# A change to a kernel

A Trainium2 kernel in Tile. Each change is traced through the code before it is run; then its result is given, and at the end why.

## The inputs

From the reference program:

~~~python
kernel_name = 'mk_adj_preln_d4_adj_128_38d3dd'
~~~

The reference program's inputs, by name, type and shape:

~~~text
x: float32 [64, 256, 128]
adj: float32 [256, 256]
L0_gnn_b_lin: float32 [256]
L0_gnn_a: float32 [256]
L1_gnn_Wi: float32 [128, 128]
L1_gnn_bi: float32 [128]
L1_gnn_We: float32 [256, 1]
L1_gnn_be: float32 [1]
L1_gnn_Wn: float32 [256, 128]
L1_gnn_bn: float32 [128]
L1_gnn_Wm: float32 [256, 128]
L1_gnn_bm: float32 [128]
L2_gnn_q: float32 [128, 128]
L2_gnn_k: float32 [128, 128]
L2_gnn_v: float32 [128, 128]
L3_gnn_w3_w: float32 [128, 256]
L3_gnn_w3_b: float32 [128]
L3_gnn_u3_w: float32 [128, 128]
L3_gnn_u3_b: float32 [128]
L3_gnn_w4_w: float32 [128, 256]
L3_gnn_w4_b: float32 [128]
L3_gnn_w5_w: float32 [128, 256]
L3_gnn_w5_b: float32 [128]
L3_gnn_u5_w: float32 [128, 128]
L3_gnn_u5_b: float32 [128]
~~~

## The kernel

This version passes the check below.

~~~python
from contextlib import ExitStack
import concourse.bass as bass
import concourse.tile as tile
from concourse import mybir
from concourse.masks import make_identity
from concourse._compat import with_exitstack
F32 = mybir.dt.float32
AF = mybir.ActivationFunctionType
ALU = mybir.AluOpType
AX = mybir.AxisListType
P = 128
N = 256
NB = 2
W = NB * N
G = 2 * NB
LN_EPS = 1e-5
FLT_MAX = 3.4028234663852886e38
STEPS = 5
INV_SQRT_D = 1.0 / (128.0 ** 0.5)
AFTER_PE = 3
def flat(t):
    return t.rearrange("p a b -> p (a b)")
class Load:
    TILES = {"dve": 1132, "act": 1604, "pool": 1800}
    def __init__(self):
        self.dve = 0.0
        self.act = 0.0
        self.pool = 0.0
    def take(self):
        e = min(self.TILES, key=lambda k: getattr(self, k) + self.TILES[k])
        setattr(self, e, getattr(self, e) + self.TILES[e])
        return e
@with_exitstack
def kernel_body(ctx: ExitStack, tc: tile.TileContext, ins: dict, out: bass.AP):
    nc = tc.nc
    x = ins["x"]
    adj = ins["adj"]
    n_groups = x.shape[0] // NB
    const = ctx.enter_context(tc.tile_pool(name="const", bufs=1))
    ps_a = ctx.enter_context(tc.tile_pool(name="ps_a", bufs=1, space=bass.MemoryType.PSUM))
    ps_b = ctx.enter_context(tc.tile_pool(name="ps_b", bufs=2, space=bass.MemoryType.PSUM))
    ps_h = ctx.enter_context(tc.tile_pool(name="ps_h", bufs=1, space=bass.MemoryType.PSUM))
    ps_s2 = ctx.enter_context(tc.tile_pool(name="ps_s2", bufs=2, space=bass.MemoryType.PSUM))
    ps_e = ctx.enter_context(tc.tile_pool(name="ps_e", bufs=2, space=bass.MemoryType.PSUM))
    def psum(shape, name):
        return ps_b.tile(shape, F32, tag="ps_b", name=name)
    def psum_a(shape, name):
        return ps_a.tile(shape, F32, tag="ps_a", name=name)
    def psum_h(shape, name):
        return ps_h.tile(shape, F32, tag="ps_h", name=name)
    ident = const.tile([P, P], F32, name="ident")
    make_identity(nc, ident)
    ones = const.tile([P, P], F32, name="ones")
    nc.gpsimd.memset(ones, 1.0)
    neg_half = const.tile([P, 2 * NB], F32, name="neg_half")
    nc.gpsimd.memset(neg_half, -0.5)
    def column(name, queue):
        v = ins[name]
        t = const.tile([P, v.shape[0] // P], F32, name="c_" + name)
        queue.dma_start(out=t, in_=v.rearrange("(c p) -> p c", p=P))
        return t
    adj_n = const.tile([P, 2, N], F32, name="adj_n")
    nc.sync.dma_start(out=adj_n, in_=adj.rearrange("(c p) m -> p c m", p=P))
    a_col = column("L0_gnn_a", nc.scalar)
    blin = column("L0_gnn_b_lin", nc.scalar)
    wi = const.tile([P, P], F32, name="wi")
    nc.sync.dma_start(out=wi, in_=ins["L1_gnn_Wi"])
    we = const.tile([P, 2], F32, name="we")
    nc.scalar.dma_start(out=we, in_=ins["L1_gnn_We"].rearrange("(c p) o -> p (c o)", p=P))
    wn1 = const.tile([P, P + 1], F32, name="wn1")
    nc.sync.dma_start(out=wn1[:, 0:P], in_=ins["L1_gnn_Wn"][0:P, :])
    wn2 = const.tile([P, P], F32, name="wn2")
    nc.sync.dma_start(out=wn2, in_=ins["L1_gnn_Wn"][P : 2 * P, :])
    wm = const.tile([P, 2, P], F32, name="wm")
    nc.sync.dma_start(out=wm, in_=ins["L1_gnn_Wm"].rearrange("(c p) o -> p c o", p=P))
    bi = column("L1_gnn_bi", nc.scalar)
    bn = column("L1_gnn_bn", nc.scalar)
    bm_bc = const.tile([P, P], F32, name="bm_bc")
    nc.scalar.dma_start(out=bm_bc, in_=ins["L1_gnn_bm"].partition_broadcast(P))
    be_bc = const.tile([P, 1], F32, name="be_bc")
    nc.scalar.dma_start(out=be_bc, in_=ins["L1_gnn_be"].partition_broadcast(P))
    vw = const.tile([P, P], F32, name="vw")
    nc.sync.dma_start(out=vw, in_=ins["L2_gnn_v"])
    biases = {k: column("L3_gnn_" + k, nc.scalar) for k in ("w3_b", "u3_b", "w4_b", "w5_b", "u5_b")}
    with tc.tile_pool(name="setup", bufs=2) as setup:
        adj_t = const.tile([P, 2, N], F32, name="adj_t")
        t_ps = psum([P, 2, N], "adj_t_ps")
        for mc in range(2):
            for c in range(2):
                nc.tensor.transpose(
                    t_ps[:, mc, bass.ts(c, P)], adj_n[:, c, bass.ts(mc, P)], ident
                )
        nc.vector.tensor_copy(adj_t, t_ps)
        mask_h = const.tile([P, 2, N], F32, name="mask_h")
        zero_h = setup.tile([P, 2, N], F32, name="zero_h")
        nc.vector.tensor_scalar(zero_h, adj_t, 0.0, 0.5 * 0.005, ALU.is_equal, ALU.mult)
        nc.vector.scalar_tensor_tensor(mask_h, adj_t, 0.5, zero_h, ALU.mult, ALU.add)
        a_win = const.tile([P, 2, 63], F32, name="a_win")
        nc.vector.memset(a_win, 0.0)
        a_rep = setup.tile([P, 2, P], F32, name="a_rep")
        nc.vector.memset(a_rep, 0.2)
        for c in range(2):
            nc.vector.tensor_scalar(
                a_win[:, c, 31:32], a_col[:, c : c + 1], 0.8, None, ALU.mult
            )
            nc.vector.tensor_scalar(
                a_rep[:, c, :], a_rep[:, c, :], a_col[:, c : c + 1], None, ALU.mult
            )
        v2_ps = psum([P, P], "v2_ps")
        for c in range(2):
            nc.tensor.matmul(
                v2_ps, lhsT=adj_n[:, c, P : 2 * P], rhs=a_rep[:, c, :],
                start=(c == 0), stop=(c == 1),
            )
        v2_rep = const.tile([P, P], F32, name="v2_rep")
        nc.vector.tensor_copy(v2_rep, v2_ps)
        wt_rep = const.tile([P, P], F32, name="wt_rep")
        nc.vector.memset(wt_rep, 1.0)
        nc.vector.tensor_scalar(wt_rep, wt_rep, we[:, 1:2], None, ALU.mult)
        nc.vector.tensor_copy(wn1[:, P : P + 1], we[:, 0:1])
        be_h = const.tile([P, 1], F32, name="be_h")
        nc.vector.tensor_scalar(be_h, be_bc, 0.5, None, ALU.mult)
        def load_t(name):
            t = setup.tile(list(ins[name].shape), F32, tag="raw", name="raw_" + name, bufs=4)
            nc.sync.dma_start(out=t, in_=ins[name])
            return t
        def transposed(src, name, scale=None):
            tp = psum([P, P], name + "_ps")
            nc.tensor.transpose(tp, src, ident)
            t = const.tile([P, P], F32, name=name)
            if scale is None:
                nc.vector.tensor_copy(t, tp)
            else:
                nc.vector.tensor_scalar(t, tp, scale, None, ALU.mult)
            return t
        q_t = transposed(load_t("L2_gnn_q"), "q_t")
        k_t = transposed(load_t("L2_gnn_k"), "k_t")
        qk_ps = psum([P, P], "qk_ps")
        nc.tensor.matmul(qk_ps, lhsT=q_t, rhs=k_t, start=True, stop=True)
        qk = const.tile([P, P], F32, name="qk")
        nc.vector.tensor_copy(qk, qk_ps)
        ws = {}
        for k in ("w3_w", "w4_w", "w5_w"):
            raw = load_t("L3_gnn_" + k)
            s = setup.tile([P, P], F32, tag="wsum", name="sum_" + k)
            nc.vector.tensor_tensor(s, raw[:, 0:P], raw[:, P : 2 * P], ALU.add)
            ws[k] = transposed(s, "t_" + k)
        u3_t = transposed(load_t("L3_gnn_u3_w"), "u3_t")
        u5_th = transposed(load_t("L3_gnn_u5_w"), "u5_th", 0.5)
        w34_t = const.tile([P, P], F32, name="w34_t")
        nc.vector.tensor_tensor(w34_t, ws["w3_w"], ws["w4_w"], ALU.subtract)
        def bias_sum(a, b, scale, name):
            t = const.tile([P, 1], F32, name=name)
            nc.vector.tensor_tensor(t, biases[a], biases[b], ALU.add)
            if scale != 1.0:
                nc.vector.tensor_scalar(t, t, scale, None, ALU.mult)
            return t
        bz = bias_sum("w3_b", "u3_b", 0.5, "bz")
        br = bias_sum("w4_b", "u3_b", 0.5, "br")
        bh = bias_sum("w5_b", "u5_b", 1.0, "bh")
    rp = ctx.enter_context(tc.tile_pool(name="relu", bufs=8))
    ap = ctx.enter_context(tc.tile_pool(name="act0", bufs=2))
    bp = ctx.enter_context(tc.tile_pool(name="act", bufs=1))
    sp = ctx.enter_context(tc.tile_pool(name="small", bufs=4))
    x_g = x.rearrange("(g b) (c p) f -> g p (b c) f", b=NB, p=P)
    out_g = out.rearrange("(g b) (c p) f -> g p (b c) f", b=NB, p=P)
    load = Load()
    def dve(n, fast=False):
        load.dve += 130 + n * 0.521 if fast else 100 + n * 1.042
        return nc.vector
    def act(n):
        load.act += 190 + n * 0.833
        return nc.scalar
    def ln_relu(pool, xt, tag, ln):
        st = sp.tile([P, G, 6], F32, tag=tag + "_st", name="bst", bufs=2)
        mv = sp.tile([P, G, 2], F32, tag=tag + "_mv", name="bmv", bufs=2)
        for g in range(G):
            dve(P).bn_stats(st[:, g, :], xt[:, g, :])
            if g & 1 or pool is ap:
                yield 1
        for g in range(G):
            dve(6).bn_aggr(mv[:, g, :], st[:, g, :])
        ve = sp.tile([P, G], F32, tag=tag + "_ve", name="bve", bufs=2)
        dve(G).tensor_scalar(ve, mv[:, :, 1], LN_EPS, None, ALU.add)
        h = pool.tile([P, G, P], F32, tag=ln, name=tag, bufs=3 if pool is ap else 1)
        dve(W).tensor_tensor(h, xt, mv[:, :, 0:1].to_broadcast([P, G, P]), ALU.subtract)
        yield 3
        rstd = sp.tile([P, G], F32, tag=tag + "_rs", name="brs", bufs=2)
        load.pool += 1300
        nc.gpsimd.tensor_tensor(rstd, ve, neg_half, ALU.pow)
        yield 2
        dve(W).scalar_tensor_tensor(
            h, h, 0.0, rstd.unsqueeze(2).to_broadcast([P, G, P]), ALU.max, ALU.mult
        )
        yield 1
        return h
    def mm(out, lhsT, rhs, **flags):
        for c in range(4):
            nc.tensor.matmul(
                out[bass.ts(c, 32), :], lhsT=lhsT[:, bass.ts(c, 32)], rhs=rhs, **flags
            )
    def tr(out, src):
        mm(out, lhsT=src, rhs=ident, start=True, stop=True)
    def transpose_blocks(pool, src, tag, space):
        tp = space([P, G, P], tag + "_ps")
        for g in range(G):
            tr(tp[:, g, :], src[:, g, :])
        yield AFTER_PE
        t = pool.tile([P, G, P], F32, tag=tag, name=tag)
        act(W).copy(t, tp)
        yield 1
        return t
    def load_x(g):
        xt = ap.tile([P, G, P], F32, tag="xt", name="xt", bufs=5)
        nc.sync.dma_start(out=xt, in_=x_g[g])
        return xt
    def head(xt, to):
        h = yield from ln_relu(ap, xt, "h0", "h0")
        h_t = yield from transpose_blocks(ap, h, "h0t", psum_h)
        s1 = ap.tile([P, 2, W], F32, tag="s1", name="s1")
        s1n = ap.tile([P, 2, W], F32, tag="s1n", name="s1n")
        for ec in range(2):
            p = psum_h([P, W], "s1_ps")
            mm(
                p, lhsT=adj_t[:, 0, bass.ts(ec, P)], rhs=flat(h_t), start=True, stop=True
            )
            yield AFTER_PE
            dve(W).tensor_scalar(s1[:, ec, :], p, blin[:, ec : ec + 1], None, ALU.add)
            dve(W, True).tensor_scalar(s1n[:, ec, :], s1[:, ec, :], -1.0, None, ALU.mult)
            yield 1
        to.update(h=h, h_t=h_t, s1=s1, s1n=s1n)
    def senders(b, of, to):
        p = ps_s2.tile([P, 2, N], F32, tag="s2_ps", name="s2_ps")
        for ec in range(2):
            mm(
                p[:, ec, :], lhsT=adj_t[:, 1, bass.ts(ec, P)],
                rhs=flat(of["h_t"][:, 2 * b : 2 * b + 2, :]), start=True, stop=True,
            )
        yield AFTER_PE
        s2 = ap.tile([P, 2, N], F32, tag="s2", name="s2")
        act(W).copy(s2, p)
        to.update(s2_ps=p, s2=s2)
        yield 1
    def pairs(b, of, snd, to):
        s1, s1n, h_t, s2, s2_ps = of["s1"], of["s1n"], of["h_t"], snd["s2"], snd["s2_ps"]
        s1n_v = s1n[:, :, bass.ts(b, N)].rearrange("p c (k g t) -> p c g k t", k=2, g=4)
        e_ps = ps_e.tile([P, 2, N], F32, tag="e", name="e_ps")
        mm(flat(e_ps), lhsT=ident, rhs=flat(adj_n), start=True, stop=False)
        for ic in range(2):
            mm(
                e_ps[:, ic, :], lhsT=v2_rep, rhs=flat(h_t[:, 2 * b : 2 * b + 2, :]),
                start=False, stop=False,
            )
        for t in range(32):
            for ec in range(2):
                r = rp.tile([P, 4, 2, N], F32, tag="r", name="r")
                for g2 in range(2):
                    who = load.take()
                    if who == "dve":
                        nc.vector.tensor_tensor(
                            r[:, 2 * g2 : 2 * g2 + 2, :, :],
                            s2_ps[:, ec : ec + 1, :].unsqueeze(1).to_broadcast([P, 2, 2, N]),
                            s1n_v[:, ec, 2 * g2 : 2 * g2 + 2, :, t : t + 1].to_broadcast(
                                [P, 2, 2, N]
                            ),
                            ALU.max,
                        )
                        continue
                    for g in (2 * g2, 2 * g2 + 1):
                        for ic in range(2):
                            i = b * N + ic * P + 32 * g + t
                            if who == "act":
                                nc.scalar.activation(
                                    r[:, g, ic, :], s2[:, ec, :], AF.Relu, bias=s1[:, ec, i : i + 1]
                                )
                            else:
                                nc.gpsimd.tensor_scalar(
                                    r[:, g, ic, :], s2[:, ec, :], FLT_MAX, s1n[:, ec, i : i + 1],
                                    ALU.min, ALU.max,
                                )
                for g in range(4):
                    nc.tensor.matmul(
                        e_ps[bass.ts(g, 32), :, :].rearrange("p a b -> p (a b)"),
                        lhsT=a_win[:, ec, 31 - t : 63 - t], rhs=flat(r[:, g, :, :]),
                        start=False, stop=(t == 31 and ec == 1),
                    )
                yield
        to["e_ps"] = e_ps
    def softmax0(b, of, e_ps, xt, x1):
        h = of["h"]
        nmax = sp.tile([P, 2], F32, tag="nmax", name="nmax")
        dve(W).tensor_reduce(nmax, e_ps, AX.X, ALU.max, negate=True)
        yield 1
        pm = ap.tile([P, 2, N], F32, tag="pm", name="pm")
        rs = sp.tile([P, 2], F32, tag="rs", name="rs")
        for ic in range(2):
            act(N + 60).activation(
                pm[:, ic, :], e_ps[:, ic, :], AF.Exp, bias=nmax[:, ic : ic + 1],
                accum_out=rs[:, ic : ic + 1],
            )
            yield 1
        rh = sp.tile([P, 2], F32, tag="rh", name="rh")
        dve(2).tensor_scalar(rh, rs, 2.0, None, ALU.mult)
        dve(2).reciprocal(rh, rh)
        pt_ps = psum_h([P, 2, N], "pt_ps")
        for jc in range(2):
            for ic in range(2):
                tr(
                    pt_ps[:, jc, bass.ts(ic, P)], pm[:, ic, bass.ts(jc, P)]
                )
        yield AFTER_PE
        pt = ap.tile([P, 2, N], F32, tag="pt", name="pt")
        dve(W).tensor_copy(pt, pt_ps)
        yield 1
        o_ps = psum_h([P, 2, P], "o0_ps")
        sg = ap.tile([P, 2, P], F32, tag="sg", name="sg")
        for ic in range(2):
            for jc in range(2):
                mm(
                    o_ps[:, ic, :], lhsT=pt[:, jc, bass.ts(ic, P)], rhs=h[:, b * 2 + jc, :],
                    start=(jc == 0), stop=(jc == 1),
                )
        yield AFTER_PE
        for ic in range(2):
            act(P).activation(sg[:, ic, :], o_ps[:, ic, :], AF.Tanh, scale=rh[:, ic : ic + 1])
        yield 1
        dve(N, True).tensor_scalar(sg, sg, 0.5, 0.5, ALU.mult, ALU.add)
        dve(N).tensor_tensor(x1[:, bass.ts(b, 2), :], xt[:, bass.ts(b, 2), :], sg, ALU.add)
        yield 1
    def elu(p, bias, tag):
        mn = bp.tile([P, W], F32, tag="elu_m", name="elu_m")
        dve(W).tensor_scalar(mn, p, bias, 0.0, ALU.add, ALU.min)
        yield 1
        rl = bp.tile([P, W], F32, tag="elu_r", name="elu_r")
        act(W).activation(rl, p, AF.Relu, bias=bias)
        ex = bp.tile([P, W], F32, tag="elu_e", name="elu_e")
        act(W).activation(ex, mn, AF.Exp)
        yield 1
        o = bp.tile([P, W], F32, tag=tag, name=tag)
        dve(W).scalar_tensor_tensor(o, ex, -1.0, rl, ALU.add, ALU.add)
        yield 1
        return o
    def layer1(x1):
        h = yield from ln_relu(bp, x1, "h1", "h")
        h_t = yield from transpose_blocks(bp, h, "h_t", psum_a)
        xh_ps = psum_a([P, W], "xh_ps")
        mm(xh_ps, lhsT=wi, rhs=flat(h_t), start=True, stop=True)
        yield AFTER_PE
        xh_t = yield from elu(xh_ps, bi, "xh_t")
        y = bp.tile([P, G, P], F32, tag="y1", name="y1")
        a_src = sp.tile([P, G], F32, tag="a_src", name="a_src")
        for b in range(NB):
            y_ps = psum_a([P, 2, P + 1], "y1_ps")
            for c in range(2):
                mm(
                    y_ps[:, c, :], lhsT=xh_t[:, bass.ts(2 * b + c, P)], rhs=wn1,
                    start=True, stop=True,
                )
            yield AFTER_PE
            dve(2).tensor_scalar(
                a_src[:, bass.ts(b, 2)], y_ps[:, :, P], 0.5, be_h, ALU.mult, ALU.add
            )
            act(N).copy(y[:, bass.ts(b, 2), :], y_ps[:, :, 0:P])
            yield 1
        tgt_ps = psum_a([P, W], "tgt_ps")
        mm(tgt_ps, lhsT=wt_rep, rhs=xh_t, start=True, stop=True)
        x1b = bp.tile([P, G, P], F32, tag="x1b", name="x1b")
        dve(W).tensor_tensor(x1b, x1, bm_bc.unsqueeze(1).to_broadcast([P, G, P]), ALU.add)
        yield AFTER_PE
        ths, e_ts = [], []
        for b in range(NB):
            th = bp.tile([P, 2, N], F32, tag="th", name="th", bufs=2)
            for jc in range(2):
                act(N).activation(
                    th[:, jc, :], tgt_ps[:, bass.ts(b, N)], AF.Tanh,
                    bias=a_src[:, 2 * b + jc : 2 * b + jc + 1], scale=0.5,
                )
            ths.append(th)
        yield 1
        for b in range(NB):
            e_t = bp.tile([P, 2, N], F32, tag="e_t", name="e_t", bufs=2)
            dve(W).scalar_tensor_tensor(e_t, ths[b], 1.0, mask_h, ALU.add, ALU.mult)
            e_ts.append(e_t)
        yield 1
        rsum_ps = psum_a([P, W], "rsum_ps")
        for b in range(NB):
            for jc in range(2):
                mm(
                    rsum_ps[:, bass.ts(b, N)], lhsT=ones, rhs=e_ts[b][:, jc, :],
                    start=(jc == 0), stop=(jc == 1),
                )
        yield AFTER_PE
        self_t = bp.tile([P, W], F32, tag="elu_m", name="self_t")
        dve(W).tensor_tensor(self_t, rsum_ps, xh_t, ALU.mult)
        yield 1
        rc_ps = psum_a([P, W], "rc_ps")
        for b in range(NB):
            for jc in range(2):
                mm(
                    rc_ps[:, bass.ts(b, N)], lhsT=y[:, b * 2 + jc, :], rhs=e_ts[b][:, jc, :],
                    start=(b == 0 and jc == 0), stop=False, skip_group_check=True,
                )
        mm(rc_ps, lhsT=wn2, rhs=self_t, start=False, stop=True, skip_group_check=True)
        yield AFTER_PE
        rc_t = yield from elu(rc_ps, bn, "rc_t")
        o1_ps = psum_a([P, G, P], "o1_ps")
        for g in range(G):
            mm(
                o1_ps[:, g, :], lhsT=rc_t[:, bass.ts(g, P)], rhs=wm[:, 0, :], start=True, stop=False
            )
            mm(
                o1_ps[:, g, :], lhsT=xh_t[:, bass.ts(g, P)], rhs=wm[:, 1, :], start=False, stop=True
            )
        yield AFTER_PE
        x2 = bp.tile([P, G, P], F32, tag="x2", name="x2")
        dve(W).tensor_tensor(x2, o1_ps, x1b, ALU.add)
        yield 1
        return x2
    def layer2(x2):
        h = yield from ln_relu(bp, x2, "h2", "h")
        h_t = yield from transpose_blocks(bp, h, "h_t", psum_a)
        g_ps = psum_a([P, W], "g_ps")
        mm(g_ps, lhsT=qk, rhs=flat(h_t), start=True, stop=True)
        yield AFTER_PE
        g_t = bp.tile([P, W], F32, tag="g_t", name="g_t")
        act(W).copy(g_t, g_ps)
        yield 1
        hv_ps = psum_a([P, G, P], "hv_ps")
        for g in range(G):
            mm(hv_ps[:, g, :], lhsT=h_t[:, g, :], rhs=vw, start=True, stop=True)
        yield AFTER_PE
        hv = bp.tile([P, G, P + 1], F32, tag="hv", name="hv")
        nc.gpsimd.memset(hv[:, :, P : P + 1], 1.0)
        dve(W).tensor_copy(hv[:, :, 0:P], hv_ps)
        yield 1
        x3 = bp.tile([P, G, P], F32, tag="x3", name="x3", bufs=2)
        pms = []
        for b in range(NB):
            s_ps = psum_a([P, 2, N], "s2_ps")
            for mc in range(2):
                mm(
                    s_ps[:, mc, :], lhsT=h_t[:, b * 2 + mc, :], rhs=g_t[:, bass.ts(b, N)],
                    start=True, stop=True,
                )
            yield AFTER_PE
            tn = bp.tile([P, 2, N], F32, tag="th", name="tn", bufs=2)
            act(W).activation(tn, s_ps, AF.Tanh, scale=INV_SQRT_D / 8.0)
            act(W).activation(tn, tn, AF.Exp, scale=8.0)
            yield 1
            pm = bp.tile([P, 2, N], F32, tag="e_t", name="pm2", bufs=2)
            dve(W).tensor_tensor(pm, tn, adj_t, ALU.mult)
            pms.append(pm)
        for b in range(NB):
            o_ps = psum_a([P, 2, P + 1], "o2_ps")
            for c in range(2):
                for mc in range(2):
                    mm(
                        o_ps[:, c, :], lhsT=pms[b][:, mc, bass.ts(c, P)], rhs=hv[:, b * 2 + mc, :],
                        start=(mc == 0), stop=(mc == 1),
                    )
            yield AFTER_PE
            rv = sp.tile([P, 2], F32, tag="rv", name="rv")
            dve(2).reciprocal(rv, o_ps[:, :, P])
            for c in range(2):
                dve(P + 60).scalar_tensor_tensor(
                    x3[:, b * 2 + c, :], o_ps[:, c, 0:P], rv[:, c : c + 1],
                    x2[:, b * 2 + c, :], ALU.mult, ALU.add,
                )
            yield 1
        return x3
    def layer3(x3, hn, h_t):
        hf = flat(h_t)
        for step in range(STEPS):
            m_ps = psum([P, W], "m_ps")
            for b in range(NB):
                for mc in range(2):
                    mm(
                        m_ps[:, bass.ts(b, N)], lhsT=hn[:, b * 2 + mc, :], rhs=adj_t[:, mc, :],
                        start=(mc == 0), stop=(mc == 1),
                    )
            g_ps = psum([P, W], "gate_ps")
            mm(g_ps, lhsT=u3_t, rhs=hf, start=True, stop=False)
            yield AFTER_PE
            m_t = bp.tile([P, W], F32, tag="m_t", name="m_t")
            act(W).copy(m_t, m_ps)
            yield 1
            mm(g_ps, lhsT=ws["w4_w"], rhs=m_t, start=False, stop=True)
            hv_ps = psum([P, W], "hv3_ps")
            mm(hv_ps, lhsT=ws["w5_w"], rhs=m_t, start=True, stop=False)
            yield AFTER_PE
            t_r = bp.tile([P, W], F32, tag="t_r", name="t_r")
            act(W).activation(t_r, g_ps, AF.Tanh, bias=br, scale=0.5)
            yield 1
            rh2 = bp.tile([P, W], F32, tag="rh2", name="rh2")
            dve(W).scalar_tensor_tensor(rh2, t_r, 1.0, hf, ALU.add, ALU.mult)
            yield 1
            mm(
                g_ps, lhsT=w34_t, rhs=m_t, start=False, stop=True, skip_group_check=True
            )
            mm(hv_ps, lhsT=u5_th, rhs=rh2, start=False, stop=True)
            yield AFTER_PE
            t_z = bp.tile([P, W], F32, tag="t_z", name="t_z")
            act(W).activation(t_z, g_ps, AF.Tanh, bias=bz, scale=0.5)
            cand = bp.tile([P, W], F32, tag="cand", name="cand")
            act(W).activation(cand, hv_ps, AF.Tanh, bias=bh)
            yield 1
            df = bp.tile([P, W], F32, tag="df", name="df")
            dve(W).tensor_tensor(df, cand, hf, ALU.subtract)
            zd = bp.tile([P, W], F32, tag="zd", name="zd")
            dve(W).scalar_tensor_tensor(zd, t_z, 1.0, df, ALU.add, ALU.mult)
            hf_new = bp.tile([P, W], F32, tag="hf", name="hf", bufs=2)
            dve(W).scalar_tensor_tensor(hf_new, zd, 0.5, hf, ALU.mult, ALU.add)
            hf = hf_new
            yield 1
            if step < STEPS - 1:
                hn = yield from transpose_blocks(bp, hf.rearrange("p (g n) -> p g n", g=G), "hn", psum)
        tp = psum([P, G, P], "y_ps")
        for g in range(G):
            tr(tp[:, g, :], hf[:, bass.ts(g, P)])
        yield AFTER_PE
        y = bp.tile([P, G, P], F32, tag="y", name="y")
        dve(W).tensor_tensor(y, tp, x3, ALU.add)
        return y
    def first_rest(g, x1):
        x2 = yield from layer1(x1)
        x3 = yield from layer2(x2)
        hn = yield from ln_relu(bp, x3, "h3", "h3")
        h_t = yield from transpose_blocks(bp, hn, "h3t", psum_a)
        chain3.add(last_rest(g, x3, hn, h_t))
    def last_rest(g, x3, hn, h_t):
        y = yield from layer3(x3, hn, h_t)
        nc.sync.dma_start(out=out_g[g], in_=y)
    def drain(piece):
        for _ in piece:
            pass
    class Chain:
        def __init__(self):
            self.queue, self.wait = [], 0
        def add(self, piece):
            self.queue.append(piece)
        def tick(self):
            self.wait -= 1
            while self.queue and self.wait <= 0:
                try:
                    self.wait = next(self.queue[0])
                except StopIteration:
                    self.queue.pop(0)
        def finish(self):
            while self.queue:
                drain(self.queue.pop(0))
            self.wait = 0
    def start(chain, piece):
        chain.add(piece)
        return
        yield
    chain0, chain12, chain3 = Chain(), Chain(), Chain()
    with tc.manual_schedule():
        xts = [load_x(g) for g in range(min(3, n_groups))]
        made, sent = {}, {}
        drain(head(xts[0], made))
        drain(senders(0, made, sent))
        for g in range(n_groups):
            of, made = made, {}
            x1 = ap.tile([P, G, P], F32, tag="x1", name="x1", bufs=3)
            if g + 3 < n_groups:
                xts.append(load_x(g + 3))
            for b in range(NB):
                snd, sent, e = sent, {}, {}
                if b == 0:
                    chain0.add(senders(1, of, sent))
                    if g + 1 < n_groups:
                        chain0.add(head(xts[g + 1], made))
                elif g + 1 < n_groups:
                    chain0.add(senders(0, made, sent))
                for _ in pairs(b, of, snd, e):
                    chain3.tick()
                    chain12.tick()
                    chain0.tick()
                chain0.finish()
                chain0.add(softmax0(b, of, e["e_ps"], xts[g], x1))
            chain0.add(start(chain12, first_rest(g, x1)))
        chain0.finish()
        chain12.finish()
        chain3.finish()
_INS = [
    "x", "adj", "L0_gnn_b_lin", "L0_gnn_a",
    "L1_gnn_Wi", "L1_gnn_bi", "L1_gnn_We", "L1_gnn_be", "L1_gnn_Wn", "L1_gnn_bn", "L1_gnn_Wm", "L1_gnn_bm",
    "L2_gnn_q", "L2_gnn_k", "L2_gnn_v",
    "L3_gnn_w3_w", "L3_gnn_w3_b", "L3_gnn_u3_w", "L3_gnn_u3_b", "L3_gnn_w4_w", "L3_gnn_w4_b",
    "L3_gnn_w5_w", "L3_gnn_w5_b", "L3_gnn_u5_w", "L3_gnn_u5_b",
]
_OUT_SHAPE = (64, 256, 128)
def kernel(**inputs):
    import numpy as _np
    import concourse.bacc as _bacc
    import concourse.tile as _tile
    from concourse import mybir as _mybir
    from concourse.bass_utils import run_bass_kernel_spmd as _run
    nc = _bacc.Bacc("TRN2", target_bir_lowering=False, num_devices=1)
    arrays, args = {}, {}
    for name in _INS:
        a = _np.ascontiguousarray(inputs[name])
        arrays[f"in_{name}_dram"] = a
        args[name] = nc.dram_tensor(
            f"in_{name}_dram", a.shape, _mybir.dt.from_np(a.dtype), kind="ExternalInput"
        ).ap()
    out = nc.dram_tensor("out_0_dram", _OUT_SHAPE, _mybir.dt.float32, kind="ExternalOutput").ap()
    with _tile.TileContext(nc) as tc:
        kernel_body(tc, args, out)
    r = _run(nc, [arrays], core_ids=[0])
    return r.results[0]["out_0_dram"]
~~~

## The check

Each version is built for the chip and then run in the instruction-level simulator with its race detector on. The run must end, and the outputs must be finite and agree with the reference within bounds. A version can fail by a data race, a semaphore race, a deadlock, NaN or inf, wrong values, a read of memory that it has not written, or a refusal by the build. The simulator fills memory that was never written with NaN and refuses most reads of bytes that still belong to an earlier tile. Tile gives a tile its slot at its first write; tiles of one tag take their slots in the order in which the code first writes them, while other ready work may be reordered; a deadlock over slots is found when the kernel is built. The race detector takes semaphore waits and drains, with what follows from them, as order. Queue order serves between TensorE's matmuls and transposes, except in the row-tile case below; on another engine it does not order a compute instruction's write after an earlier compute instruction's read, whatever the distance. It also counts as data races, when nothing orders them, two engines on one PSUM bank and 32-partition quadrant, reads included; two matmuls from different row tiles of one tiling mode into one bank and quadrant; and two Pool instructions in which different Q7 cores both read or both write the same 16 partitions, the cores being counted from each operand's start partition. A wait on an engine's compute instruction covers its earlier compute instructions. Most reads of SBUF or PSUM bytes last written under another tensor's name are refused, padding included.

## Change 1, to the kernel above

~~~diff
--- before.py
+++ after.py
@@ -2,7 +2,7 @@
 import concourse.bass as bass
 import concourse.tile as tile
 from concourse import mybir
-from concourse.masks import make_identity
+from concourse.masks import make_identity, make_upper_triangular
 from concourse._compat import with_exitstack
 F32 = mybir.dt.float32
 AF = mybir.ActivationFunctionType
@@ -18,6 +18,8 @@
 STEPS = 5
 INV_SQRT_D = 1.0 / (128.0 ** 0.5)
 AFTER_PE = 3
+MERGED = {t for t in range(32) if t % 8 in (2, 4, 7)}
+AHEAD = 2
 def flat(t):
     return t.rearrange("p a b -> p (a b)")
 class Load:
@@ -95,14 +97,121 @@
         zero_h = setup.tile([P, 2, N], F32, name="zero_h")
         nc.vector.tensor_scalar(zero_h, adj_t, 0.0, 0.5 * 0.005, ALU.is_equal, ALU.mult)
         nc.vector.scalar_tensor_tensor(mask_h, adj_t, 0.5, zero_h, ALU.mult, ALU.add)
+        def dve_col(name):
+            return setup.tile([P, 2], F32, name=name)
+        sgn = dve_col("sgn")
+        nc.vector.tensor_scalar(sgn, a_col, 0.0, None, ALU.is_ge)
+        tri = setup.tile([P, P], F32, name="tri")
+        make_upper_triangular(nc, tri, 1.0, diag=False)
+        before = psum([P, 4], "before_ps")
+        nc.tensor.matmul(before[:, 0:1], lhsT=tri, rhs=sgn[:, 0:1], start=True, stop=True)
+        nc.tensor.matmul(before[:, 1:2], lhsT=ones, rhs=sgn[:, 0:1], start=True, stop=False)
+        nc.tensor.matmul(before[:, 1:2], lhsT=tri, rhs=sgn[:, 1:2], start=False, stop=True)
+        nc.tensor.matmul(before[:, 2:3], lhsT=ones, rhs=sgn[:, 0:1], start=True, stop=False)
+        nc.tensor.matmul(before[:, 2:3], lhsT=ones, rhs=sgn[:, 1:2], start=False, stop=True)
+        bef = setup.tile([P, 3], F32, name="bef")
+        nc.vector.tensor_copy(bef, before[:, 0:3])
+        n_pos = bef[:, 2:3]
+        places = setup.tile([P, 2, P], F32, name="places")
+        nc.gpsimd.iota(
+            places, pattern=[[1, 2], [2, P]], base=0, channel_multiplier=0,
+            allow_small_or_imprecise_dtypes=True,
+        )
+        e_idx, p_two = dve_col("e_idx"), dve_col("p_two")
+        nc.gpsimd.iota(
+            e_idx, pattern=[[P, 2]], base=0, channel_multiplier=1,
+            allow_small_or_imprecise_dtypes=True,
+        )
+        nc.gpsimd.iota(
+            p_two, pattern=[[1, 2]], base=0, channel_multiplier=2,
+            allow_small_or_imprecise_dtypes=True,
+        )
+        neg_pl, place, dif = dve_col("neg_pl"), dve_col("place"), dve_col("dif")
+        nc.vector.scalar_tensor_tensor(
+            neg_pl, e_idx, n_pos, bef[:, 0:2], ALU.add, ALU.subtract
+        )
+        nc.vector.tensor_tensor(dif, bef[:, 0:2], neg_pl, ALU.subtract)
+        nc.vector.tensor_tensor(dif, dif, sgn, ALU.mult)
+        nc.vector.tensor_tensor(place, dif, neg_pl, ALU.add)
+        a_neg, a_abs, last, a_abs1 = (
+            dve_col("a_neg"), dve_col("a_abs"), dve_col("last"), dve_col("a_abs1"),
+        )
+        nc.vector.tensor_scalar(a_neg, a_col, -1.0, None, ALU.mult)
+        nc.vector.tensor_tensor(a_abs, a_col, a_neg, ALU.max)
+        nc.vector.tensor_scalar(last, place, n_pos, None, ALU.is_equal)
+        nc.vector.tensor_tensor(a_abs1, a_abs, last, ALU.mult)
+        nc.vector.tensor_tensor(a_abs1, a_abs, a_abs1, ALU.subtract)
+        perm = setup.tile([P, 2, 2, P], F32, name="perm")
+        for src in range(2):
+            for c, size in ((0, a_abs), (1, a_abs1)):
+                nc.vector.tensor_scalar(
+                    perm[:, src, c, :], places[:, c, :], place[:, src : src + 1],
+                    size[:, src : src + 1], ALU.is_equal, ALU.mult,
+                )
+        w_p = const.tile([P, 2, N], F32, name="w_p")
+        for half in range(2):
+            p = psum([P, N], "w_p_ps")
+            for src in range(2):
+                nc.tensor.matmul(
+                    p, lhsT=adj_n[:, src, bass.ts(half, P)], rhs=flat(perm[:, src, :, :]),
+                    start=(src == 0), stop=(src == 1),
+                )
+            nc.vector.tensor_copy(w_p[:, half, :], p)
+        blin_p = const.tile([P, 2], F32, name="blin_p")
+        p = psum([P, 2], "blin_ps")
+        for c in range(2):
+            for src in range(2):
+                nc.tensor.matmul(
+                    p[:, c : c + 1], lhsT=perm[:, src, c, :], rhs=blin[:, src : src + 1],
+                    start=(src == 0), stop=(src == 1),
+                )
+        nc.vector.tensor_copy(blin_p, p)
         a_win = const.tile([P, 2, 63], F32, name="a_win")
         nc.vector.memset(a_win, 0.0)
+        for c in range(2):
+            w = a_win[:, c, 31:32]
+            nc.vector.tensor_scalar(w, p_two[:, c : c + 1], n_pos, None, ALU.is_lt)
+            nc.vector.tensor_scalar(w, w, 1.6, -0.8, ALU.mult, ALU.add)
+        odd = setup.tile([P, 1], F32, name="odd")
+        nc.vector.tensor_scalar(odd, p_two[:, 1:2], n_pos, None, ALU.is_equal)
+        p = psum([P, 1], "odd_ps")
+        nc.tensor.matmul(p, lhsT=ones, rhs=odd, start=True, stop=True)
+        odd_all = setup.tile([P, 1], F32, name="odd_all")
+        nc.vector.tensor_copy(odd_all, p)
+        left, left_n, left_b = dve_col("left"), dve_col("left_n"), dve_col("left_b")
+        nc.vector.tensor_tensor(left, a_col, last, ALU.mult)
+        nc.vector.tensor_scalar(left, left, odd_all, 0.8, ALU.mult, ALU.mult)
+        nc.vector.tensor_scalar(left_n, left, -1.0, None, ALU.mult)
+        nc.vector.tensor_tensor(left_b, left_n, blin, ALU.mult)
+        left_rep = setup.tile([P, 2, P], F32, name="left_rep")
+        nc.vector.memset(left_rep, 1.0)
+        for c in range(2):
+            nc.vector.tensor_scalar(
+                left_rep[:, c, :], left_rep[:, c, :], left[:, c : c + 1], None, ALU.mult
+            )
+        left2 = const.tile([P, P], F32, name="left2")
+        p = psum([P, P], "left2_ps")
+        for c in range(2):
+            nc.tensor.matmul(
+                p, lhsT=adj_n[:, c, P : 2 * P], rhs=left_rep[:, c, :],
+                start=(c == 0), stop=(c == 1),
+            )
+        nc.vector.tensor_copy(left2, p)
+        left1 = const.tile([P, 2], F32, name="left1")
+        p = psum([P, 2], "left1_ps")
+        for c in range(2):
+            nc.tensor.matmul(
+                p[:, 0:1], lhsT=adj_n[:, c, 0:P], rhs=left_n[:, c : c + 1],
+                start=(c == 0), stop=(c == 1),
+            )
+        for c in range(2):
+            nc.tensor.matmul(
+                p[:, 1:2], lhsT=ones, rhs=left_b[:, c : c + 1], start=(c == 0), stop=(c == 1)
+            )
+        nc.vector.tensor_copy(left1, p)
         a_rep = setup.tile([P, 2, P], F32, name="a_rep")
         nc.vector.memset(a_rep, 0.2)
         for c in range(2):
-            nc.vector.tensor_scalar(
-                a_win[:, c, 31:32], a_col[:, c : c + 1], 0.8, None, ALU.mult
-            )
             nc.vector.tensor_scalar(
                 a_rep[:, c, :], a_rep[:, c, :], a_col[:, c : c + 1], None, ALU.mult
             )
@@ -161,7 +270,7 @@
     rp = ctx.enter_context(tc.tile_pool(name="relu", bufs=8))
     ap = ctx.enter_context(tc.tile_pool(name="act0", bufs=2))
     bp = ctx.enter_context(tc.tile_pool(name="act", bufs=1))
-    sp = ctx.enter_context(tc.tile_pool(name="small", bufs=4))
+    sp = ctx.enter_context(tc.tile_pool(name="small", bufs=3))
     x_g = x.rearrange("(g b) (c p) f -> g p (b c) f", b=NB, p=P)
     out_g = out.rearrange("(g b) (c p) f -> g p (b c) f", b=NB, p=P)
     load = Load()
@@ -222,10 +331,10 @@
         for ec in range(2):
             p = psum_h([P, W], "s1_ps")
             mm(
-                p, lhsT=adj_t[:, 0, bass.ts(ec, P)], rhs=flat(h_t), start=True, stop=True
+                p, lhsT=w_p[:, 0, bass.ts(ec, P)], rhs=flat(h_t), start=True, stop=True
             )
             yield AFTER_PE
-            dve(W).tensor_scalar(s1[:, ec, :], p, blin[:, ec : ec + 1], None, ALU.add)
+            dve(W).tensor_scalar(s1[:, ec, :], p, blin_p[:, ec : ec + 1], None, ALU.add)
             dve(W, True).tensor_scalar(s1n[:, ec, :], s1[:, ec, :], -1.0, None, ALU.mult)
             yield 1
         to.update(h=h, h_t=h_t, s1=s1, s1n=s1n)
@@ -233,58 +342,96 @@
         p = ps_s2.tile([P, 2, N], F32, tag="s2_ps", name="s2_ps")
         for ec in range(2):
             mm(
-                p[:, ec, :], lhsT=adj_t[:, 1, bass.ts(ec, P)],
+                p[:, ec, :], lhsT=w_p[:, 1, bass.ts(ec, P)],
                 rhs=flat(of["h_t"][:, 2 * b : 2 * b + 2, :]), start=True, stop=True,
             )
         yield AFTER_PE
         s2 = ap.tile([P, 2, N], F32, tag="s2", name="s2")
         act(W).copy(s2, p)
-        to.update(s2_ps=p, s2=s2)
+        yield 1
+        p2 = psum_h([P, N + 2], "left_ps")
+        mm(
+            p2[:, 0:N], lhsT=left2, rhs=flat(of["h_t"][:, 2 * b : 2 * b + 2, :]),
+            start=True, stop=True,
+        )
+        for ic in range(2):
+            mm(
+                p2[:, N + ic : N + ic + 1], lhsT=of["h_t"][:, 2 * b + ic, :], rhs=left1[:, 0:1],
+                start=True, stop=True,
+            )
+        yield AFTER_PE
+        v = sp.tile([P, 2], F32, tag="left_v", name="left_v")
+        dve(2).tensor_scalar(v, p2[:, N : N + 2], left1[:, 1:2], None, ALU.add)
+        adj_l = ap.tile([P, 2, N], F32, tag="adj_l", name="adj_l")
+        for ic in range(2):
+            dve(N).scalar_tensor_tensor(
+                adj_l[:, ic, :], p2[:, 0:N], v[:, ic : ic + 1], adj_n[:, ic, :], ALU.min, ALU.add
+            )
+        to.update(s2_ps=p, s2=s2, adj_l=adj_l)
         yield 1
     def pairs(b, of, snd, to):
         s1, s1n, h_t, s2, s2_ps = of["s1"], of["s1n"], of["h_t"], snd["s2"], snd["s2_ps"]
         s1n_v = s1n[:, :, bass.ts(b, N)].rearrange("p c (k g t) -> p c g k t", k=2, g=4)
         e_ps = ps_e.tile([P, 2, N], F32, tag="e", name="e_ps")
-        mm(flat(e_ps), lhsT=ident, rhs=flat(adj_n), start=True, stop=False)
+        mm(flat(e_ps), lhsT=ident, rhs=flat(snd["adj_l"]), start=True, stop=False)
         for ic in range(2):
             mm(
                 e_ps[:, ic, :], lhsT=v2_rep, rhs=flat(h_t[:, 2 * b : 2 * b + 2, :]),
                 start=False, stop=False,
             )
+        def make(t, ec):
+            r = rp.tile([P, 4, 2, N], F32, tag="r", name="r")
+            for g2 in range(2):
+                who = load.take()
+                if who == "dve":
+                    nc.vector.tensor_tensor(
+                        r[:, 2 * g2 : 2 * g2 + 2, :, :],
+                        s2_ps[:, ec : ec + 1, :].unsqueeze(1).to_broadcast([P, 2, 2, N]),
+                        s1n_v[:, ec, 2 * g2 : 2 * g2 + 2, :, t : t + 1].to_broadcast([P, 2, 2, N]),
+                        ALU.max,
+                    )
+                    continue
+                for g in (2 * g2, 2 * g2 + 1):
+                    for ic in range(2):
+                        i = b * N + ic * P + 32 * g + t
+                        if who == "act":
+                            nc.scalar.activation(
+                                r[:, g, ic, :], s2[:, ec, :], AF.Relu, bias=s1[:, ec, i : i + 1]
+                            )
+                        else:
+                            nc.gpsimd.tensor_scalar(
+                                r[:, g, ic, :], s2[:, ec, :], FLT_MAX, s1n[:, ec, i : i + 1],
+                                ALU.min, ALU.max,
+                            )
+            return r
+        def merge(t, r):
+            for g in range(4):
+                for ic in range(2):
+                    i = b * N + ic * P + 32 * g + t
+                    load.dve += 325
+                    nc.vector.scalar_tensor_tensor(
+                        r[:, g, ic, :], s2_ps[:, 1, :], s1n[:, 1, i : i + 1], r[:, g, ic, :],
+                        ALU.max, ALU.add,
+                    )
+        batches = []
         for t in range(32):
-            for ec in range(2):
-                r = rp.tile([P, 4, 2, N], F32, tag="r", name="r")
-                for g2 in range(2):
-                    who = load.take()
-                    if who == "dve":
-                        nc.vector.tensor_tensor(
-                            r[:, 2 * g2 : 2 * g2 + 2, :, :],
-                            s2_ps[:, ec : ec + 1, :].unsqueeze(1).to_broadcast([P, 2, 2, N]),
-                            s1n_v[:, ec, 2 * g2 : 2 * g2 + 2, :, t : t + 1].to_broadcast(
-                                [P, 2, 2, N]
-                            ),
-                            ALU.max,
-                        )
-                        continue
-                    for g in (2 * g2, 2 * g2 + 1):
-                        for ic in range(2):
-                            i = b * N + ic * P + 32 * g + t
-                            if who == "act":
-                                nc.scalar.activation(
-                                    r[:, g, ic, :], s2[:, ec, :], AF.Relu, bias=s1[:, ec, i : i + 1]
-                                )
-                            else:
-                                nc.gpsimd.tensor_scalar(
-                                    r[:, g, ic, :], s2[:, ec, :], FLT_MAX, s1n[:, ec, i : i + 1],
-                                    ALU.min, ALU.max,
-                                )
-                for g in range(4):
-                    nc.tensor.matmul(
-                        e_ps[bass.ts(g, 32), :, :].rearrange("p a b -> p (a b)"),
-                        lhsT=a_win[:, ec, 31 - t : 63 - t], rhs=flat(r[:, g, :, :]),
-                        start=False, stop=(t == 31 and ec == 1),
-                    )
-                yield
+            batches += [(t, 2)] if t in MERGED else [(t, 0), (t, 1)]
+        early = {}
+        for k, (t, ec) in enumerate(batches):
+            if k + AHEAD < len(batches) and batches[k + AHEAD][1] == 2:
+                early[k + AHEAD] = make(batches[k + AHEAD][0], 0)
+            if ec == 2:
+                r = early.pop(k)
+                merge(t, r)
+            else:
+                r = make(t, ec)
+            for g in range(4):
+                nc.tensor.matmul(
+                    e_ps[bass.ts(g, 32), :, :].rearrange("p a b -> p (a b)"),
+                    lhsT=a_win[:, ec % 2, 31 - t : 63 - t], rhs=flat(r[:, g, :, :]),
+                    start=False, stop=(k == len(batches) - 1),
+                )
+            yield
         to["e_ps"] = e_ps
     def softmax0(b, of, e_ps, xt, x1):
         h = of["h"]
~~~

### Trace

1. The hunks in order.
 - Import of `make_upper_triangular`; constants `MERGED` (t%8 in 2, 4, 7) and `AHEAD = 2`.
 - Setup: sign count, `place`, `perm`, then const tiles `w_p`, `blin_p`, `left2`, `left1`. `a_win` now holds ±0.8. PSUM goes through tag `ps_b`.
 - `small` pool: bufs 4 to 3.
 - `head`: `w_p` and `blin_p` replace `adj_t` and `blin`.
 - `senders`: `w_p`, a new `left_ps` in tag `ps_h`, new tiles `left_v` and `adj_l`.
 - `pairs`: `adj_l` replaces `adj_n`; 52 batches replace 64; merged batches add the ec=1 half in place on VectorE.

2. Is `place` a permutation? `tri` has ones strictly above the diagonal, so `before[:, 0:1]` counts nonnegative entries ahead in chunk 0. Column 1 adds all of chunk 0, and column 2 is the total `n_pos`. `neg_pl` = e + n_pos − bef, and `place` is bef where sgn=1, else neg_pl. Positives fill 0..n_pos−1 and negatives follow. Column 3 of `before` is never written, but only `before[:, 0:3]` is copied. The start flags for later columns clear bits of finished columns, not their data.

3. Layout. `places[:, c, q]` = c+2q, so pair q holds places 2q and 2q+1, one per chunk. `w_p[m, half, c*128+q]` sums adj_n[e, half*128+m] times perm, which is |a_e| for the matching e. That has the layout that `adj_t` gave as lhsT. `blin_p` contracts the same perm with blin. `p_two` = 2p+c gives `a_win` +0.8 below n_pos, −0.8 above.

4. Do merged pairs share a sign? With n_pos = 5, places 4 and 5 differ. Place 5 is odd (c=1), and `a_abs1` zeroes it there, so its scaled s1, s2 and bias are all 0 and it adds nothing. With even n_pos, place n_pos lies in c=0, where `a_abs` is used in full. Using `a_win[:, ec % 2, ...]`, index 0 for ec=2, is therefore correct.

5. Is the dropped term returned? `left` = 0.8·a at place n_pos, only if `odd_all` is 1, and a is negative. left·relu(s1+s2) = min(left·s2, −left·s1) + left·s1, and the last part is constant along a softmax row. `p2[:, 0:N]` is left·s2 in every row. `v` is −left·(lin+blin), from `left_n` and `left_b`. `adj_l` = min(p2, v) + adj_n, row i = ic·128+p, matching `e_ps[:, ic, :]`. VectorE's max form likewise drops only a row constant. The 0.2 linear part in `v2_rep` is untouched.

6. Operands. iota writes SBUF from Pool. Each scalar_tensor_tensor has at most one PSUM tensor: `p2` with adj_n and pointer `v`; `s2_ps` with `r` and pointer `s1n`. All VectorE operands start at partition 0. Two pointer scalars (place and size) are both fp32. `left_ps` is 258·4 = 1032 bytes, within a bank. Banks are 1+2+1+2+2 = 8, unchanged.

7. Batches. The list begins (0,0),(0,1),(1,0),(1,1),(2,2),(3,0),(3,1),(4,2). At k=2, `early[4]` is made; at k=4 it is popped. At k=5, `early[7]` is made. The last batch, k=51, is (31,2), made at k=49, and takes stop. The first merged k is 4, so no pop misses. An early tile spans at most three batches against 8 slots; its readers are written well before the eighth following `r` tile. Its merge is a tracked read after the make, and the matmul a tracked read after the merge.

8. Can fewer ticks starve the chains, so that a slot's next write precedes its release? Ticks per group fall from 128 to 104.
 - chain12: layer1 45, layer2 36, final norm and transpose 12, so 93.
 - chain3: five steps of 14, four transposes of 4, and 3, so 89.
 - chain0 at b=0: softmax0 12, senders 8, head 22, so 42 of 52; at b=1, 20; it is also drained by `finish()`.
 
 First_rest starts near tick 12 and ends near 105, before the next start at 116. Layer3 runs 105 to 194, before 209. `x3` (2), `x1` (3) and h3t (1) are released in time.

9. Does `ps_h` with one slot cross itself? `left_ps`, `s1_ps`, `pt_ps`, `o0_ps` and `h0t_ps` are all used in chain0, which runs one piece at a time; the two initial drains are also sequential. `adj_l` has two slots: one read at the start of pairs(b), the other written for b+1. `chain0.finish()` precedes the next pairs, so the key exists and the bytes are written.

10. Space, in bytes per partition, rounded to 32.
 - relu: 8·8192 = 65536.
 - act0: h0 6144, h0t 4096, s1 8192, s1n 8192, xt 10240, s2 4096, adj_l 4096, pm 4096, pt 4096, sg 2048, x1 6144: 61440.
 - act: 30 slots of 2048 and hv 2080: 63520.
 - const: 20064, of which 2624 is new.
 - small: 1536 for norm tiles and 6 tags·3·32 = 576: 2112.
 
 The sum is 212672. The Trainium skill gives about 208 KiB usable, which leaves a few hundred bytes at most. The setup pool closes before these later pools open. The margin is thin, and unseen builder constants could eat it; the cut to 3 bufs points to a fitted size.

11. Does bufs=3 in `small` bind? `nmax`, `rs`, `rh` and `left_v` live within one chain0 piece, `a_src` and `rv` within one chain12 piece. Three slots suffice.

12. Weighing. Algebra, slots and pacing close. The riskiest new access is the in-place `merge` on `r` ahead of its matmul, closed by `early.pop(k)` and the tile dependencies on `r`. What remains is the thin margin and the unseen helper `make_upper_triangular`. A pass is the forecast.

Verdict before the run: it passes the check (chance of passing: 83 in 100).

### Result

The version deadlocked.

~~~text
DeadlockException: Deadlock detected!
Tile h3_75021 (needed by I-75022, InstTensorTensor from kernel.py::295) is waiting for a slot of tag 'h3' (without tag= or offset=, a tile's tag is its name) of pool 'act' (bufs=1); all of that tag's slots are held by h3_74539.
If the tiles on a line above must be live at the same time, raise bufs= for their tag or give some of them another tag.
  line 755, in kernel: with _tile.TileContext(nc) as tc:
~~~

## Trying a fix

Tile h3_75021 is first written by I-75022, the subtraction in `ln_relu`, while h3_74539 holds the only `h3` slot. Fewer batches leave 104 ticks per group. `first_rest` of the last group but one starts near tick 13 of the last group and needs 93 ticks, so the pairs end a few ticks before it does. `chain12.finish()` then drains its rest, which only queues `last_rest` on `chain3`, and drains the final `first_rest` at once. That writes the new `h3` before any step-0 matmul of `layer3` has read the old one; those reads follow in `chain3.finish()`. The 52 `batches` set it off; 128 ticks left room. `layer3` must advance between the two. Ticking both chains at the tail supplies this and releases `h3t` too, without more SBUF.

~~~diff
--- before.py
+++ after.py
@@ -728,5 +728,7 @@
             chain0.add(start(chain12, first_rest(g, x1)))
         chain0.finish()
-        chain12.finish()
+        while chain12.queue:
+            chain3.tick()
+            chain12.tick()
         chain3.finish()
 _INS = [
~~~

The queued `last_rest` starts a tick or so after the older `first_rest` ends. Its step 0 takes 14 ticks, while the final `first_rest` reaches its `h3` write only after some 84, so `h3` and `h3t` are both released in time. `x3` has two slots, and the loop repeats the steady interleaving, adding no tile. What remains is a hidden fault: values in the new setup algebra. Chance of passing: 88 in 100.

The patched version passed the check.

The run confirms that the slot deadlock is gone and that the values hold in the simulator; the patched version was not run on a chip. The patch cures the fault for the check: the last two pieces of `chain12` now alternate with `chain3`, as they do inside the group loop. It gives up no part of the change and takes no extra slot. `chain0.finish()` may stay, since its pieces write no `h3`.

## Why change 1 failed

Rule, from the message and the code: under this manual order, with one slot, the old tile's last reader must be issued before the new tile's first write if it would otherwise stand behind work that waits for that write, as here on TensorE. For `h3` those readers are the `m_ps` matmuls of `layer3` step 0.

At 128 ticks the same closing lines were safe: `first_rest` ended near 107 and `layer3` began near 108, so its step 0, 14 ticks long, was issued before the closing drains began. Nothing in the three `finish()` calls themselves kept that order.

On a chip. The build stops while the instructions are being ordered, so no program exists and nothing reaches a chip.

The trace in hindsight. No step visited the three `finish()` lines of `chain0`, `chain12` and `chain3` after the group loop. Step 8 came closest: "First_rest starts near tick 12 and ends near 105, before the next start at 116". It assumed that a following group's ticks always come, and closed "h3t (1)" on the steady state alone; it never named `h3`. At the tail its "released in time" is false: the closing drains would write the new `h3t`, too, before `layer3` has read the old one.

Its own numbers held the answer: 105 exceeds the 104 ticks of the last group, so the hand-over to `chain3` falls inside `chain12.finish()`. A closer count moves the start to about 14 and the end to 107, with the same conclusion.

Step 9 looks at the two initial drains and at the `chain0.finish()` inside the group loop, not at the closing ones. Step 12's "slots and pacing close" was therefore false. The thin margin and the helper that it held open are not what the message reports, and the patched version passed with both unchanged.

To carry over. When a change shortens the loop that paces interleaved chains, recount where each chain stands after the last trip, and run the closing drains in code order against every tag whose tiles pass from one chain to another, with its number of slots.
